# A change to a kernel

A Trainium2 kernel in raw Bass for eight cores. Each change is traced through the code before it is run; then its result is given, and at the end why.

## The inputs

From the reference program:

~~~python
kernel_name = 'mk_seq_preln_d1_jaxref_2048_0d474c'
def setup_inputs(seed: int = 0):
    np.random.seed(seed)
    _w = jnp.asarray
    def _L0_attn_setup():
        import jax, jax.numpy as jnp
        import numpy as np
        HID = 2048
        EXPAND = 2
        INTER = EXPAND * HID
        NH = 64
        HD = 64
        NG = 8
        SS = 128
        CK = 4
        CH = 256
        EPS = 1e-06
        CONV_DIM = INTER + 2 * NG * SS
        PROJ = INTER + CONV_DIM + NH
        B_SZ, SEQ = (2, 2048)
        def segment_sum(x):
            T = x.shape[-1]
            x = jnp.repeat(x[..., None], T, axis=-1)
            x = jnp.where(jnp.tril(jnp.ones((T, T), dtype=bool), k=-1), x, 0.0)
            s = jnp.cumsum(x, axis=-2)
            return jnp.where(jnp.tril(jnp.ones((T, T), dtype=bool), k=0), s, -jnp.inf)
        key = jax.random.key(seed)
        ks = jax.random.split(key, 6)
        sc = 0.02
        return {'input_states': jax.random.normal(ks[0], (B_SZ, SEQ, HID), dtype=jnp.float32), 'in_proj_w': jax.random.normal(ks[1], (HID, PROJ), dtype=jnp.float32) * sc, 'conv_w': jax.random.normal(ks[2], (CK, 1, CONV_DIM), dtype=jnp.float32) * sc, 'conv_b': jnp.zeros((CONV_DIM,), dtype=jnp.float32), 'dt_bias': jnp.ones((NH,), dtype=jnp.float32), 'A_log': jnp.log(jnp.arange(1, NH + 1, dtype=jnp.float32)), 'D': jnp.ones((NH,), dtype=jnp.float32), 'norm_w': jnp.ones((INTER,), dtype=jnp.float32), 'out_proj_w': jax.random.normal(ks[3], (INTER, HID), dtype=jnp.float32) * sc}
    _L0_attn_in = _L0_attn_setup()
    def _L0_ffn_setup():
        import jax, jax.numpy as jnp
        import numpy as np
        D_MODEL = 2048
        D_EXPERT = 8192
        EPS = 1e-08
        def ternary_quant(w):
            scale = jnp.mean(jnp.abs(w)) + EPS
            q = jnp.clip(jnp.round(w / scale), -1.0, 1.0) * scale
            return w + jax.lax.stop_gradient(q - w)
        key = jax.random.key(seed)
        k_x, k_up, k_gate, k_down = jax.random.split(key, 4)
        std_in = 1.0 / np.sqrt(D_MODEL)
        std_exp = 1.0 / np.sqrt(D_EXPERT)
        return {'x': jax.random.normal(k_x, (4, 2048, D_MODEL), dtype=jnp.float32), 'W_up': jax.random.normal(k_up, (D_EXPERT, D_MODEL), dtype=jnp.float32) * std_in, 'W_gate': jax.random.normal(k_gate, (D_EXPERT, D_MODEL), dtype=jnp.float32) * std_in, 'W_down': jax.random.normal(k_down, (D_MODEL, D_EXPERT), dtype=jnp.float32) * std_exp}
    _L0_ffn_in = _L0_ffn_setup()
    _d = {
        "L0_attn_input_states": _L0_attn_in["input_states"],
        "L0_attn_in_proj_w": _L0_attn_in["in_proj_w"],
        "L0_attn_conv_w": _L0_attn_in["conv_w"],
        "L0_attn_conv_b": _L0_attn_in["conv_b"],
        "L0_attn_dt_bias": _L0_attn_in["dt_bias"],
        "L0_attn_A_log": _L0_attn_in["A_log"],
        "L0_attn_D": _L0_attn_in["D"],
        "L0_attn_norm_w": _L0_attn_in["norm_w"],
        "L0_attn_out_proj_w": _L0_attn_in["out_proj_w"],
        "L0_ffn_W_up": _L0_ffn_in["W_up"],
        "L0_ffn_W_gate": _L0_ffn_in["W_gate"],
        "L0_ffn_W_down": _L0_ffn_in["W_down"],
    }
    _x0 = _d["L0_attn_input_states"]
    _d["L0_attn_input_states"] = jax.random.normal(jax.random.fold_in(jax.random.key(seed), 1), (8, 2048, 2048), dtype=_x0.dtype)
    del _x0
    return _d
~~~

## The kernel

This version passes the check below. Parts that the changes do not touch are left out, as marked.

~~~python
import numpy as np
import ml_dtypes
import concourse.bass as bass
import concourse.mybir as mybir
from contextlib import ExitStack
from concourse.bass_utils import run_bass_kernel_spmd
F32 = mybir.dt.float32
BF16 = mybir.dt.bfloat16
AF = mybir.ActivationFunctionType
ALU = mybir.AluOpType
AX = mybir.AxisListType
T = 2048
DM = 2048
INTER = 4096
NH, HDIM, NG, SSZ = 64, 64, 8, 128
CONV_DIM = 6144
PROJ = 10304
DE = 8192
EPS_LN = 1e-5
EPS_RMS = 1e-6
EPS_Q = 1e-8
NSLAB = 48
NW = 11
def make_consts():
    c = {}
    c["ident_b"] = np.eye(128, dtype=ml_dtypes.bfloat16)
    c["cums_pos"] = np.triu(np.ones((128, 128), np.float32))
    c["ones_f"] = np.ones((128, 128), np.float32)
    c["rev_strict"] = np.tril(np.ones((128, 128), np.float32), -1)
    c["mask_neg"] = (-1e30 * np.tril(np.ones((128, 128)), -1)).astype(ml_dtypes.bfloat16)
    ind = np.zeros((128, 8, 128), np.float32)
    for r in range(24):
        ind[r, r % 8] = 1.0
    c["head_ind"] = ind.reshape(128, 1024).astype(ml_dtypes.bfloat16)
    st = np.zeros((128, 128), np.float32)
    st[24:27] = -1.0
    c["minus_rows"] = st.astype(ml_dtypes.bfloat16)
    return c
class K:
    def __init__(self):
        self.nc = bass.Bass("TRN2", target_bir_lowering=False)
        self.ctx = ExitStack()
    def sb(self, name, cols, dt, rows=128):
        return self.ctx.enter_context(self.nc.sbuf_tensor(name, [rows, cols], dt))
    def sem(self, name):
        return self.ctx.enter_context(self.nc.semaphore(name))
    def vb(self, kb, cols):
        o = int(kb * 512)
        return self.M[:, o:o + cols]
    def vf(self, kb, cols):
        return self.vb(kb, 2 * cols).bitcast(F32)
    def build(self):
        nc = self.nc
        inp = lambda n, s, d=F32: nc.dram_tensor(n, list(s), d, kind="ExternalInput").ap()
        scr = lambda n, s, d: nc.dram_tensor(n, list(s), d, kind="Internal").ap()
# ... lines 56 to 63 left out
        const_in = [
            ("ident_b", 128, BF16, 128, None), ("eps128", 4, F32, 128, None),
            ("ones_f", 128, F32, 128, None),
            ("convw", NSLAB * 4, F32, 128, None), ("convb", NSLAB, F32, 128, None),
            ("mask_neg", 128, BF16, 128, None), ("dtb128", NH, F32, 128, 145.25),
            ("dcol", 32, F32, 128, None), ("nwcol", 32, F32, 128, None),
            ("cums_pos", 128, F32, 128, 144), ("rev_strict", 128, F32, 128, 144.5),
            ("alog128", NH, F32, 128, 145.5),
            ("minus_rows", 128, BF16, 128, 173), ("minus_rows", 128, BF16, 128, 173.25),
            ("head_ind", 1024, BF16, 128, 169), ("head_ind", 1024, BF16, 128, 171)]
        self.consts = []
        c, src = {}, {}
        for n, w, d, r, kb in const_in:
            if kb is None:
                c[n] = self.sb("c_" + n, w, d, r)[:, :]
            else:
                c[n] = self.vb(kb, w) if d == BF16 else self.vf(kb, w)
            if n not in src:
                src[n] = inp(n, (r, w), d)
            self.consts.append((c[n], src[n]))
        self.c = c
        self.out = nc.dram_tensor("out", [T, DM], F32, kind="ExternalOutput").ap()
        self.tern_s = scr("tern_s", (192, 128, 2048), BF16)
        self.wo_b = scr("wo_b", (INTER, DM), BF16)
        self.dec_s = scr("dec_s", (8, 2, 8, 3, 8, 128), BF16)
        self.eac_s = scr("eac_s", (8, 2, 8, 8, 128), BF16)
        self.tab_s = scr("tab_s", (8, 128, 3, 128), F32)
        self.ynT_s = scr("ynT_s", (16, 128, 32, 128), BF16)
        self.x1_s = scr("x1_s", (T, DM), F32)
        self.x2T_s = scr("x2T_s", (128, 8, 16, 128), BF16)
        self.c_expa = self.vf(145.75, NH)
        self.sums = self.sb("abs_sums", 256, F32)
        self.c_scal = self.sb("c_scal", 16, F32)
        self.st2 = self.sb("ln_stats", 80, F32)
        self.t1, self.t2 = self.vf(153, 1024), self.vf(157, 1024)
        self.wdt = self.vb(161, 1024)
        self.r1 = self.vf(165, 1024)
        self.tabs = [self.vf(o, 1024) for o in (196, 200, 161)]
        self.split = [self.vb(o, 1024) for o in (181, 183, 189, 191)]
        self.P = self.ctx.enter_context(nc.psum_tensor("pb", [128, 4096], F32))
        self.pb = [self.P[:, i * 512:(i + 1) * 512] for i in range(8)]
# ... lines 105 to 158 left out
        self.ctx.close()
        return nc
    def join(self, e):
        self.phase += 1
        e.drain().then_inc(self.s_phase, 1)
        e.wait_ge(self.s_phase, 5 * self.phase)
    def declare(self):
        s = self.sem
        self.s_const = s("const_landed")
        self.s_jl = [s("job_landed0"), s("job_landed1")]
        self.s_job = s("job_done")
        self.s_vl = s("vector_job_landed")
        self.s_vjob = s("vector_job_done")
        self.s_wow = [s("wo_written0"), s("wo_written1")]
        self.s_jd = [s(f"down_job_landed{i}") for i in range(4)]
        self.s_djob = s("down_job_done")
        self.s_red = s("sums_reduced")
        self.s_sum = s("sums_broadcast")
        self.s_scl = s("mean_done")
        self.s_scal = s("scales_ready")
        self.s_x = [s(f"x_landed{i}") for i in range(3)]
        self.s_lnst = s("ln1_stat_step")
        self.s_lnrs = s("ln1_rstd_step")
# ... lines 182 to 191 left out
        self.s_tg = [s("group_tables_landed0"), s("group_tables_landed1")]
        self.s_wl = [s(f"w_slab_landed{i}") for i in range(NW)]
        self.s_dn = s("slab_done")
        self.s_rel = s("slab_evicted")
# ... lines 196 to 200 left out
        self.s_dmm = s("decay_exponents_done")
        self.s_sm = [s("decay_rows_landed0"), s("decay_rows_landed1")]
        self.s_eac = [s("eac_landed0"), s("eac_landed1")]
        self.s_trd = s("chunk_evicted")
# ... lines 205 to 246 left out
    def act_consts(self, e):
        for dst, src in self.consts:
            e.dma_start(out=dst, in_=src).then_inc(self.s_const, 16)
        e.wait_ge(self.s_const, 16 * len(self.consts))
        e.activation(self.c_expa[:, :], self.c["alog128"], AF.Exp)
    def wtile(self, t):
        if t >= 128:
            return self.wd_in[t - 128]
        return (self.wg_in if t % 2 else self.wu_in)[t // 2]
    def x_buf(self, tt):
        return self.vf(112 + 8 * (tt % 3), 2048)
    def xl1(self, tt):
        return self.vb(136 + 4 * (tt % 2), 2048)
    def xlnT(self):
        return self.vb(0, 32768).rearrange("p (k c) -> p k c", k=16)
    def ln1_bank(self, tt, half):
        return self.pb[4 + 2 * (tt % 2) + half].bitcast(BF16)
# ... lines 264 to 288 left out
    def dve_ln1_evict(self, e, tt):
        e.wait_ge(self.s_lntr, 2 * tt + 1)
        e.tensor_copy(self.xlnT()[:, 0:8, tt * 128:(tt + 1) * 128],
                      self.ln1_bank(tt, 0).rearrange("p (k c) -> p k c", c=128)
                      ).then_inc(self.s_lnevV, 1)
# ... lines 294 to 319 left out
    def w_slot(self, s):
        return self.vb(64 + 4 * (s % NW), 2048)
    def feat(self, j):
        return self.feats()[:, j, :]
    def feats(self):
        return self.vb(112, 9216).rearrange("p (j c) -> p j c", j=6)
    def gates(self):
        return self.vb(130, 6144).rearrange("p (j c) -> p j c", j=4)
    def xc(self, v):
        o = 142 * 512 + 520 * (v % 6)
        return self.M[:, o:o + 517]
    def acc(self, v):
        return self.vf(148.25 + 2.0625 * (v % 2), 514)
    def at(self, kb, q, cols):
        w = cols * 2 / 1024
        return self.vb(kb + w * (q % 2), cols)
    def Ebuf(self, q):
        return self.at(153, q, 1024)
    def Mbuf(self, q):
        return self.at(157, q, 1024)
    def Chbuf(self, q):
        return self.at(161, q, 1024)
    def eac(self, q):
        return self.at(165, q, 1024)
    def mov(self, q):
        return self.at(169, q, 1024)
    def stat(self, q):
        return self.at(173, q, 128)
    def sc(self, q):
        return self.at(173.5, q, 128)
    def btm(self, q):
        return self.at(174, q, 128)
    def hsdt(self, q):
        return self.at(175, q, 1024)
    def hsdt_heads(self, q):
        return self.hsdt(q).rearrange("p (a x d) -> p a x d", a=4, x=4)[:, :, 0:4:3, :]
    def hsdec(self, q):
        return self.at(179, q, 512)
    def S32(self):
        return self.vf(181, 512)
    def Stmp(self):
        return self.vf(183, 512)
    def Spad(self, q):
        return self.at(185, q, 1024)
    def yf(self, q):
        return self.at(189, q, 512)
    def dhs(self, q):
        return self.at(191, q, 512)
    def hg(self, k, q):
        o = 384 * (q // 16 % 2) + 128 * k + q % 16 * 8
        return self.vf(193, 768)[:, o:o + 8]
    def wait_tables(self, e, q):
        e.wait_ge(self.s_tg[q // 16 % 2], 16 * (q // 32 + 1))
    def by_group(self, t):
        return t.rearrange("p (g c h) -> p c g h", g=8, c=16)
    def slabs_of(self, hf):
        return range(5 * hf, 5 * hf + 5)
    def steps_of(self, m, hf):
        return [q for q in (4 * m - 5 + 2 * hf, 4 * m - 4 + 2 * hf) if 0 <= q < 128]
    def pos(self, q):
        return q * 128 % 1536
    def n_upd(self, q):
        return 15 * (q // 16) + min(q % 16, 14) + 1
    def pe_dt(self, e):
        e.wait_ge(self.s_wdt, 16)
        for tt in range(16):
            for k in range(16):
                mm = e.matmul(self.pb[6 + tt // 8][:, (tt % 8) * 64:(tt % 8 + 1) * 64],
# ... lines 388 to 443 left out
    def sp_dt(self, e):
        for k in range(3):
            if k == 0:
                e.wait_ge(self.s_spt, 1)
            else:
                e.wait_ge(self.s_dtA, 3 + k)
            e.dma_start(out=self.tab_s.transpose([2, 1, 0, 3])[k],
                        in_=self.tabs[k].rearrange("p (g c) -> p g c", g=8)).then_inc(self.s_tab, 16)
        for k in (3, 0, 1, 2):
            if k == 3:
                e.wait_ge(self.s_dtA, 7)
            elif k:
                e.wait_ge(self.s_dtV, 4 + k)
            for cp in range(2):
                for g in range(8):
                    r = cp * 64 + g * 8
                    src = self.split[k][r:r + 8, :].rearrange("h (c l) -> h c l", c=8)
                    dst = self.eac_s[:, cp, g] if k == 3 else self.dec_s[:, cp, g, k]
                    e.dma_start(out=dst.transpose([1, 0, 2]), in_=src).then_inc(self.s_tab, 16)
        e.wait_ge(self.s_tab, 16 * 67)
    def pe_fused(self, e):
        e.wait_ge(self.s_dtA, 7)
        e.wait_ge(self.s_dtV, 4)
        for m in range(34):
            for hf in range(2):
                steps = self.steps_of(m, hf)
                for i, j in enumerate(self.slabs_of(hf)):
                    if m < 32:
                        self.pe_slab(e, m, j)
                    if i < 2:
                        for q in steps:
                            if (q - (4 * m - 5)) % 2 == i:
                                self.pe_x1(e, m, q)
                    for q in steps:
                        if i == 2 + 2 * ((q - (4 * m - 5)) % 2):
                            self.pe_x2(e, q)
    def pe_slab(self, e, m, j):
        n = 10 * m + j
        g, tb = divmod(m, 4)
        s = 10 * g + j
        w = self.w_slot(s)
        if tb == 0:
            e.wait_ge(self.s_wl[s % NW], 16 * (s // NW + 1))
        if n >= 3:
            e.wait_ge(self.s_rel, n - 2)
        for k in range(16):
            mm = e.matmul(self.pb[n % 3], w[:, k * 128:(k + 1) * 128],
                          self.xlnT()[:, k, tb * 512:(tb + 1) * 512],
                          start=(k == 0), stop=(k == 15))
        mm.then_inc(self.s_dn, 1)
    def tr_bank(self):
        return self.pb[3].bitcast(BF16)
    def scores(self):
        return self.pb[3][:, 320:448]
    def pe_x1(self, e, m, q):
        p = self.pos(q)
        e.wait_ge(self.s_sil, 6 * min(m, 32))
        if q:
            e.wait_ge(self.s_trd, 3 * q)
        for j in range(5):
            e.transpose(self.tr_bank()[:, j * 128:(j + 1) * 128], self.feat(j)[:, p:p + 128],
                        self.c["ident_b"])
        e.matmul(self.scores(), self.feat(4)[:, p:p + 128], self.feat(5)[:, p:p + 128],
                 start=True, stop=True).then_inc(self.s_x1, 1)
        e.wait_ge(self.s_sm[q % 2], 32 * (q // 2 + 1))
        if q:
            e.wait_ge(self.s_exp, q)
        for b in range(2):
            e.matmul(self.pb[4 + b].rearrange("p (h l) -> p h l", h=4), self.c["ident_b"],
                     self.c["mask_neg"].unsqueeze(1).broadcast_to([128, 4, 128]),
                     start=True, stop=False)
        for b in range(2):
            mm = e.matmul(self.pb[4 + b], self.stat(q), self.mov(q)[:, b * 512:(b + 1) * 512],
                          start=False, stop=True)
        mm.then_inc(self.s_dmm, 1)
    def pe_x2(self, e, q):
        c = q % 16
        e.wait_ge(self.s_dh, q + 1)
        e.wait_ge(self.s_m, q + 1)
        if q:
            e.wait_ge(self.s_yev, q)
        e.matmul(self.pb[6], self.c["ident_b"],
                 self.dhs(q), start=True, stop=False)
        if c:
            e.wait_ge(self.s_ch, q + 1)
            e.wait_ge(self.s_scast, self.n_upd(q - 1))
        for h in range(8):
            y = self.pb[6][:, (h // 2) * 128:(h // 2 + 1) * 128]
            mm = e.matmul(y, self.hsdt(q)[:, h * 128:(h + 1) * 128],
                          self.Mbuf(q)[:, h * 128:(h + 1) * 128], start=False,
                          stop=(c == 0 and h == 7))
            if c:
                mm = e.matmul(y, self.Spad(q)[:, h * 128:(h + 1) * 128],
                              self.Chbuf(q)[:, h * 128:(h + 1) * 128], start=False,
                              stop=(h == 7))
        mm.then_inc(self.s_y, 1)
        e.wait_ge(self.s_hdec, q + 1)
        if q:
            e.wait_ge(self.s_sadd, self.n_upd(q - 1))
        e.matmul(self.pb[7], self.btm(q), self.hsdec(q), start=True, stop=True
                 ).then_inc(self.s_x2, 1)
    def dve_fused(self, e):
        for i in range(2):
            e.memset(self.hsdt(i), 0.0)
            e.memset(self.Spad(i), 0.0).then_inc(self.s_clr, 1)
        for v in range(6):
            e.memset(self.xc(v), 0.0).then_inc(self.s_clr, 1)
        last = None
        for m in range(34):
            for hf in range(2):
                steps = self.steps_of(m, hf)
                if last is not None:
                    self.dve_y(e, last)
                if m + hf and m <= 32 and 6 * m + 3 * hf <= 192:
                    self.dve_conv(e, 6 * m + 3 * hf - 1)
                if steps:
                    self.dve_tr(e, steps[0])
                if m < 32:
                    self.dve_conv(e, 6 * m + 3 * hf)
                if steps:
                    self.dve_job(e, steps[0])
                for q in steps:
                    if q != steps[0]:
                        self.dve_tr(e, q)
                    self.dve_ch(e, q)
                    self.dve_m(e, q)
                if len(steps) == 2 or (steps and m == 33):
                    self.dve_y(e, steps[0])
                last = steps[1] if len(steps) == 2 else (steps[0] if steps and m < 33 else None)
                if m < 32:
                    self.dve_conv(e, 6 * m + 3 * hf + 1)
                if len(steps) == 2:
                    self.dve_job(e, steps[1])
    def conv_width(self, v):
        tb = v // 6 % 4
        return (2 if tb == 0 else 0), (514 if tb == 3 else 512)
    def cw(self, v, k):
        s = self.conv_slab(v)
        return self.c["convw"][:, s * 4 + k:s * 4 + k + 1]
    def conv_slab(self, v):
        g, j = v // 24, v % 6
        return 4 * g + j if j < 4 else 32 + 8 * (j - 4) + g
    def dve_conv(self, e, v):
        lo, hi = self.conv_width(v)
        x, a = self.xc(v), self.acc(v)
        e.wait_ge(self.s_tap, v + 1)
        for i, k in enumerate((0, 2, 3)):
            if i:
                e.wait_ge(self.s_cv, 4 * v + i)
            e.scalar_tensor_tensor(a[:, lo:hi], x[:, lo + k:hi + k], self.cw(v, k), a[:, lo:hi],
                                   ALU.mult, ALU.add).then_inc(self.s_cv, 1)
        if v // 6 % 4 == 3:
            e.memset(x[:, 0:3], 0.0).then_inc(self.s_cv, 1)
        else:
            e.tensor_copy(x[:, 0:3], x[:, 512:515]).then_inc(self.s_cv, 1)
    def dve_tr(self, e, q):
        e.wait_ge(self.s_x1, q + 1)
        if q >= 2:
            e.wait_ge(self.s_x2, q - 1)
        e.tensor_copy(self.sc(q), self.scores()).then_inc(self.s_trd, 1)
        e.tensor_copy(self.btm(q), self.tr_bank()[:, 512:640]).then_inc(self.s_trd, 1)
        self.wait_tables(e, q)
        e.tensor_tensor(self.hsdt_heads(q),
                        self.tr_bank()[:, 0:512].rearrange("p (a x d) -> p a x d", a=4, x=2),
                        self.hg(0, q).rearrange("p (a x) -> p a x", a=4).unsqueeze(3)
                        .broadcast_to([128, 4, 2, 64]), ALU.mult).then_inc(self.s_trd, 1)
    def dve_ch(self, e, q):
        p = self.pos(q)
        e.wait_ge(self.s_eac[q % 2], 16 * (q // 2 + 1))
        h8 = lambda t: t.rearrange("p (h l) -> p h l", h=8)
        e.tensor_tensor(h8(self.Chbuf(q)), h8(self.eac(q)),
                        self.feat(5)[:, p:p + 128].unsqueeze(1).broadcast_to([128, 8, 128]),
                        ALU.mult).then_inc(self.s_ch, 1)
    def dve_m(self, e, q):
        h8 = lambda t: t.rearrange("p (h l) -> p h l", h=8)
        e.wait_ge(self.s_exp, q + 1)
        e.wait_ge(self.s_trd, 3 * q + 1)
        e.tensor_tensor(h8(self.Mbuf(q)), h8(self.Ebuf(q)),
                        self.sc(q).unsqueeze(1).broadcast_to([128, 8, 128]), ALU.mult
                        ).then_inc(self.s_m, 1)
    def dve_y(self, e, q):
        p, c = self.pos(q), q % 16
        e.wait_ge(self.s_y, q + 1)
        e.wait_ge(self.s_rel, 10 * (q // 4 + 1))
        if q >= 2:
            e.wait_ge(self.s_yw[q % 2], 16 * (q // 2))
        e.tensor_tensor(self.yf(q).rearrange("p (j l) -> p j l", j=4),
                        self.pb[6].rearrange("p (j l) -> p j l", j=4),
                        self.gates()[:, :, p:p + 128], ALU.mult).then_inc(self.s_yev, 1)
        if c == 15:
            return
        e.wait_ge(self.s_x2, q + 1)
        if c:
            e.wait_ge(self.s_smul, q - q // 16 * 2)
            e.wait_ge(self.s_scast, self.n_upd(q - 1))
            e.tensor_add(self.S32(), self.Stmp(), self.pb[7]).then_inc(self.s_sadd, 1)
        else:
            if q:
                e.wait_ge(self.s_scast, self.n_upd(q - 1))
            e.tensor_copy(self.S32(), self.pb[7]).then_inc(self.s_sadd, 1)
    def act_fused(self, e):
        e.wait_ge(self.s_clr, 8)
        e.wait_ge(self.s_tab, 16 * 67)
        self.load_job(e, 0)
        last = None
        for m in range(34):
            for hf in range(2):
                steps = self.steps_of(m, hf)
                v, n = 6 * m + 3 * hf, 10 * m + 5 * hf
                if last is not None:
                    self.act_state(e, last)
                if m + hf and v <= 192:
                    self.act_silu(e, v - 1)
                job = 3 * (2 * m + hf)
                if m < 32:
                    self.act_job(e, job)
                    self.act_evict(e, v, n)
                for q in steps:
                    self.act_exp(e, q)
                if m < 32:
                    self.act_silu(e, v)
                    self.act_job(e, job + 1)
                    self.act_gate(e, n + 1)
                    self.act_evict(e, v + 1, n + 2)
                if len(steps) == 2:
                    self.act_state(e, steps[0])
                if m < 32:
                    self.act_silu(e, v + 1)
                    self.act_job(e, job + 2)
                    self.act_gate(e, n + 3)
                    self.store_wo(e, job + 2)
                    self.act_evict(e, v + 2, n + 4)
                last = steps[-1] if steps and m < 33 else None
        for i in range(2):
            e.wait_ge(self.s_wow[i], 16 * 32)
    def job_buf(self, i):
        return self.vf(196 + 4 * (i % 2), 1024)
    def job_out(self, i):
        return self.vb(196 + 4 * (i % 2), 1024)
    def wo_half(self, dram, w):
        return dram[w // 2 * 128:w // 2 * 128 + 128, w % 2 * 1024:w % 2 * 1024 + 1024]
    def sum_col(self, t, half):
        o = 128 * (t % 2) + t // 2 * 2 + half
        return self.sums[:, o:o + 1]
    def load_job(self, e, i):
        n, k = divmod(i, 3)
        if i > 4 and (i - 2) % 3 == 2:
            e.wait_ge(self.s_wow[i % 2], 16 * len([w for w in range(2, i - 1, 3) if w % 2 == i % 2]))
        src = self.wo_half(self.wo, n) if k == 2 else self.wtile(2 * n + k)[:, 0:1024]
        e.dma_start(out=self.job_buf(i), in_=src).then_inc(self.s_jl[i % 2], 16)
    def act_job(self, e, i):
        n, k = divmod(i, 3)
        e.wait_ge(self.s_jl[i % 2], 16 * (i // 2 + 1))
        if k < 2:
            e.activation(self.job_out(i), self.job_buf(i), AF.Abs,
                         accum_out=self.sum_col(2 * n + k, 0)).then_inc(self.s_job, 1)
        else:
            e.activation(self.job_out(i), self.job_buf(i), AF.Identity,
                         scale=self.c["nwcol"][:, n // 2:n // 2 + 1]).then_inc(self.s_job, 1)
        if i < 191:
            if i:
                e.wait_ge(self.s_job, i)
            self.load_job(e, i + 1)
    def store_wo(self, e, i):
        e.wait_ge(self.s_job, i + 1)
        e.dma_start(out=self.wo_half(self.wo_b, i // 3), in_=self.job_out(i)
                    ).then_inc(self.s_wow[i % 2], 16)
    def dve_job(self, e, q):
        e.wait_ge(self.s_vl, 16 * (q + 1))
        e.tensor_reduce(self.sum_col(q, 1), self.vf(108, 1024), axis=AX.X, op=ALU.add,
                        apply_absolute_value=True).then_inc(self.s_vjob, 1)
    def load_dve_job(self, e, q):
        if q:
            e.wait_ge(self.s_vjob, q)
        e.dma_start(out=self.vf(108, 1024), in_=self.wtile(q)[:, 1024:2048]).then_inc(self.s_vl, 16)
    def act_evict(self, e, v, n):
        s = self.conv_slab(v)
        lo, hi = self.conv_width(v)
        e.wait_ge(self.s_dn, n + 1)
        if v >= 6:
            e.wait_ge(self.s_cv, 4 * (v - 6) + 4)
        e.activation(self.xc(v)[:, 3:515], self.pb[n % 3], AF.Copy).then_inc(self.s_rel, 1)
        e.wait_ge(self.s_rel, n + 1)
        e.activation(self.acc(v)[:, lo:hi], self.xc(v)[:, lo + 1:hi + 1], AF.Identity,
                     scale=self.cw(v, 1), bias=self.c["convb"][:, s:s + 1]).then_inc(self.s_tap, 1)
    def act_silu(self, e, v):
        m, j = v // 6, v % 6
        lo, hi = self.conv_width(v)
        a = 512 * m - 2 + lo
        e.wait_ge(self.s_cv, 4 * v + 3)
        if m >= 3:
            e.wait_ge(self.s_x2, 4 * m - 8)
        if a % 1536 == 1534:
            e.activation(self.feat(j)[:, 1534:1536], self.acc(v)[:, lo:lo + 2], AF.Silu)
            lo, a = lo + 2, a + 2
        e.activation(self.feat(j)[:, a % 1536:a % 1536 + hi - lo], self.acc(v)[:, lo:hi], AF.Silu
                     ).then_inc(self.s_sil, 1)
    def act_gate(self, e, n):
        m, j = n // 10, (n % 10) // 2
        e.wait_ge(self.s_dn, n + 1)
        if m >= 3:
            e.wait_ge(self.s_yev, 4 * m - 8)
        p = 512 * m % 1536
        e.activation(self.gates()[:, self.gate_of(n % 10), p:p + 512], self.pb[n % 3], AF.Silu
                     ).then_inc(self.s_rel, 1)
    def gate_of(self, j):
        return (1, 3, 6, 8).index(j)
    def act_exp(self, e, q):
        e.wait_ge(self.s_dmm, q + 2)
        if q >= 2:
            e.wait_ge(self.s_m, q - 1)
        e.activation(self.Ebuf(q), self.P[:, 2048:3072], AF.Exp).then_inc(self.s_exp, 1)
    def act_state(self, e, q):
        if q % 16 == 15:
            return
        e.wait_ge(self.s_sadd, self.n_upd(q))
        e.activation(self.Spad(q + 1).rearrange("p (a x d) -> p a x d", a=4, x=4)[:, :, 0:4:3, :],
                     self.S32().rearrange("p (a x d) -> p a x d", a=4, x=2), AF.Copy
                     ).then_inc(self.s_scast, 1)
    def load_w(self, e, s):
        e.dma_start(out=self.w_slot(s), in_=self.wps[s]).then_inc(self.s_wl[s % NW], 16)
    def pool_ln1(self, e):
        e.dma_start(out=self.wdt, in_=self.wdt_in).then_inc(self.s_wdt, 16)
        for s in range(NW):
            if s in (0, 3):
                e.wait_ge(self.s_lnx, 8 + 5 * (s // 3))
            self.load_w(e, s)
    def pool_fused(self, e):
        e.wait_ge(self.s_tab, 16 * 67)
        for m in range(34):
            for hf in range(2):
                for q in self.steps_of(m, hf):
                    first = (q - (4 * m - 5)) % 2 == 0
                    if first:
                        self.pool_smult(e, q)
                    self.pool_step(e, m, q)
                    if not first:
                        self.pool_smult(e, q)
                if m % 4 == 3 and m < 32:
                    for j in self.slabs_of(hf):
                        s = 10 * (m // 4) + j + NW
                        if s < 80:
                            e.wait_ge(self.s_dn, 10 * m + j + 1)
                            self.load_w(e, s)
    def pool_step(self, e, m, q):
        p, g = self.pos(q), q // 16
        e.wait_ge(self.s_sil, 6 * min(m, 32))
        if q >= 2:
            e.wait_ge(self.s_x2, q - 1)
        e.tensor_tensor(self.dhs(q).rearrange("p (j l) -> p j l", j=4),
                        self.feats()[:, 0:4, p:p + 128],
                        self.c["dcol"][:, 4 * g:4 * g + 4].unsqueeze(2).broadcast_to([128, 4, 128]),
                        ALU.mult).then_inc(self.s_dh, 1)
        e.wait_ge(self.s_trd, 3 * q + 3)
        self.wait_tables(e, q)
        e.tensor_tensor(self.hsdec(q).rearrange("p (a x d) -> p a x d", a=4, x=2),
                        self.hsdt_heads(q),
                        self.hg(1, q).rearrange("p (a x) -> p a x", a=4).unsqueeze(3)
                        .broadcast_to([128, 4, 2, 64]), ALU.mult).then_inc(self.s_hdec, 1)
    def pool_smult(self, e, q):
        c = q % 16
        if c in (0, 15):
            return
        e.wait_ge(self.s_sadd, self.n_upd(q - 1))
        self.wait_tables(e, q)
        e.tensor_tensor(self.Stmp().rearrange("p (h d) -> p h d", h=8),
                        self.S32().rearrange("p (h d) -> p h d", h=8),
                        self.hg(2, q).unsqueeze(2).broadcast_to([128, 8, 64]),
                        ALU.mult).then_inc(self.s_smul, 1)
    def sp_fused(self, e):
        self.load_tables(e, 0)
        for i in range(2):
            self.load_step(e, i)
        self.load_dve_job(e, 0)
        for q in range(128):
            if q < 127:
                self.load_dve_job(e, q + 1)
            e.wait_ge(self.s_yev, q + 1)
            e.dma_start(out=self.ynT_s[q % 16][:, q // 16 * 4:q // 16 * 4 + 4, :],
                        in_=self.yf(q).rearrange("p (j l) -> p j l", j=4)
                        ).then_inc(self.s_yw[q % 2], 16)
            if q + 2 < 128:
                self.load_step(e, q + 2)
            if q % 16 == 3 and q < 112:
                e.wait_ge(self.s_x2, q // 16 * 16)
                self.load_tables(e, q // 16 + 1)
        for i in range(2):
            e.wait_ge(self.s_yw[i], 16 * 64)
    def load_tables(self, e, g):
        e.dma_start(out=self.vf(193, 768)[:, 384 * (g % 2):384 * (g % 2) + 384],
                    in_=self.tab_s[g].rearrange("p k c -> p (k c)")).then_inc(self.s_tg[g % 2], 16)
    def load_step(self, e, q):
        g, c = divmod(q, 16)
        if q >= 2:
            e.wait_ge(self.s_dmm, q)
            e.wait_ge(self.s_ch, q - 1)
        e.dma_start(out=self.stat(q)[0:24, :],
                    in_=self.dec_s[c // 2, c % 2, g].rearrange("k h l -> (k h) l")).then_inc(self.s_sm[q % 2], 16)
        e.dma_start(out=self.mov(q)[24:27, :],
                    in_=self.dec_s[c // 2, c % 2, g].rearrange("k h l -> k (h l)")).then_inc(self.s_sm[q % 2], 16)
        e.dma_start(out=self.eac(q),
                    in_=self.eac_s[c // 2, c % 2, g].rearrange("h l -> (h l)").unsqueeze(0)
                    .broadcast_to([128, 1024])).then_inc(self.s_eac[q % 2], 16)
    def wo_slab(self, k):
        return self.vb(4 * k, 2048)
    def yn_buf(self, tt):
        return self.vb(176 + 8 * (tt % 2), 4096)
    def xr_buf(self, tt):
        return self.vf(160 + 8 * (tt % 2), 2048)
    def xl2(self):
        return self.vb(192, 2048)
    def xT(self):
        return self.vb(128, 16384).rearrange("p (t k c) -> p t k c", t=8, k=16)
    def x2_stage(self, tt):
        return self.xT()[:, tt % 2]
    def x2_dst(self, tt):
        return self.x2_stage(tt) if tt < 8 else self.xT()[:, tt - 8]
    def tok(self, dram, tt):
        r = (tt + 8) % 16 * 128
        return dram[r:r + 128, :]
    def wait_x2_free(self, e, tt):
        if tt >= 8:
            for i in range(2):
                e.wait_ge(self.s_x2w[i], 16 * 4)
        elif tt >= 2:
            e.wait_ge(self.s_x2w[tt % 2], 16 * (tt // 2))
    def sp_out(self, e):
# ... lines 871 to 880 left out
    def gram(self, tt):
        return self.pb[5][:, (tt % 2) * 128:(tt % 2 + 1) * 128]
    def pe_out_mm(self, e, u, k):
        tt, db = divmod(u, 4)
        y = self.yn_buf(tt)[:, k * 128:(k + 1) * 128]
        mm = e.matmul(self.pb[u % 5], y, self.wo_slab(k)[:, db * 512:(db + 1) * 512],
# ... lines 887 to 889 left out
        if db == 0:
            mm = e.matmul(self.gram(tt), y, y, start=(k == 0 and tt != 1),
                          stop=(k == 31 and tt != 0))
            if k == 31:
                mm.then_inc(self.s_gram, 1)
    def pe_out(self, e):
        for k in range(32):
            e.wait_ge(self.s_wo[k], 16)
            for u in range(5):
                if k == 0 and u % 4 == 0:
                    e.wait_ge(self.s_yn[u // 4], 16)
                self.pe_out_mm(e, u, k)
# ... lines 902 to 904 left out
        for u in range(5, 64):
            tt, db = divmod(u, 4)
            e.wait_ge(self.s_oadd, u - 4)
            if db == 0:
# ... lines 909 to 912 left out
            if db == 2:
                if tt >= 2:
                    e.wait_ge(self.s_oevV, tt - 1)
                    e.wait_ge(self.s_oevA, tt - 1)
                else:
                    e.wait_ge(self.s_scal, 1)
                self.pe_ln2_transpose(e, tt - 1, self.pt)
# ... lines 920 to 965 left out
    def dve_ln2_evict(self, e, tt, banks):
        e.wait_ge(self.s_otr, 2 * tt + 1)
        self.wait_x2_free(e, tt)
        e.tensor_copy(self.x2_dst(tt)[:, 0:8, :], banks[0].rearrange("p (k c) -> p k c", c=128)
                      ).then_inc(self.s_oevV, 1)
    def act_ln2_evict(self, e, tt, banks):
        e.wait_ge(self.s_otr, 2 * tt + 2)
        self.wait_x2_free(e, tt)
        e.activation(self.x2_dst(tt)[:, 8:16, :], banks[1].rearrange("p (k c) -> p k c", c=128),
                     AF.Copy).then_inc(self.s_oevA, 1)
# ... lines 976 to 1034 left out
    def ring(self, t):
        return self.vb(160 + 4 * (t % 4), 2048)
    def w_stage(self, t):
        return self.vf(176 + 8 * (t % 2), 2048)
    def h(self, es):
        return self.vb(2 * es, 1024)
    def x1_piece(self, v):
        return self.vf(196 + 2 * (v % 4), 512)
    def up_banks(self, n):
        return 4 * ((n + 1) % 2)
# ... lines 1045 to 1165 left out
    def dve_ffn(self, e):
        for half in range(2):
# ... lines 1168 to 1176 left out
            for m in range(32):
                db, g8 = divmod(m, 8)
                if half == 0 and m < 31:
                    self.quantise(e, 130 + 2 * m)
                    self.quantise(e, 131 + 2 * m)
# ... lines 1182 to 1189 left out
    def out_piece(self, dram, v):
        half, db, j = v // 32, v // 8 % 4, v % 8
        r = half * 1024 + (j + 4) % 8 * 128
        return dram[r:r + 128, db * 512:(db + 1) * 512]
# ... lines 1194 to 1198 left out
    def down_buf(self, i):
        return self.vf((152, 156, 196, 200)[i % 4], 1024)
    def load_down_job(self, e, i):
        e.dma_start(out=self.down_buf(i),
                    in_=self.wd_in[i // 2][:, i % 2 * 1024:i % 2 * 1024 + 1024]
                    ).then_inc(self.s_jd[i % 4], 16)
    def act_down_jobs(self, e, part):
        for i in range(128 * part // 40, 128 * (part + 1) // 40):
            e.wait_ge(self.s_jd[i % 4], 16 * (i // 4 + 1))
            e.activation(self.down_buf(i).bitcast(BF16)[:, 0:1024], self.down_buf(i), AF.Abs,
                         accum_out=self.sums[:, i:i + 1]).then_inc(self.s_djob, 1)
            if i and i + 3 < 128:
                e.wait_ge(self.s_djob, i)
                self.load_down_job(e, i + 3)
    def act_ffn(self, e):
        for half in range(2):
            for n in range(64):
                b = self.up_banks(n)
                e.wait_ge(self.s_umm, 64 * half + n + 1)
                e.activation(self.h(n), self.P[:, b * 512:(b + 2) * 512], AF.Silu,
                             scale=self.c_scal[:, 7:8]).then_inc(self.s_usil, 1)
                if half == 0 and n == 3:
                    self.act_scales(e, 2, 3, self.pb[self.up_banks(4) + 2])
            if half == 0:
# ... lines 1223 to 1235 left out
def slabs(w):
    w = np.asarray(w, np.float32).reshape(64, 128, 16, 128)
    return np.ascontiguousarray(w.transpose(0, 3, 2, 1)).reshape(64, 128, 2048)
def pieces(w):
    w = np.asarray(w, np.float32).T.reshape(16, 4, 128, 4, 512)
    return np.ascontiguousarray(w.transpose(3, 0, 2, 1, 4)).reshape(64, 128, 2048)
def in_slabs(w):
    w = np.asarray(w, np.float32)
    cols = []
    for g in range(NG):
        hs = [INTER + g * 512 + j * 128 for j in range(4)]
        gate = [g * 512 + j * 128 for j in range(4)]
        bc = [2 * INTER + g * 128, 2 * INTER + NG * SSZ + g * 128]
        cols += [hs[0], gate[0], hs[1], gate[1], hs[2], hs[3], gate[2], bc[0], gate[3], bc[1]]
    s = np.stack([w[:, o:o + 128] for o in cols]).reshape(80, 16, 128, 128)
    return np.ascontiguousarray(s.transpose(0, 2, 1, 3)).reshape(80, 128, 2048)
def prep_base(L0_attn_in_proj_w, L0_attn_conv_w, L0_attn_conv_b, L0_attn_dt_bias,
              L0_attn_A_log, L0_attn_D, L0_attn_norm_w, L0_attn_out_proj_w,
              L0_ffn_W_up, L0_ffn_W_gate, L0_ffn_W_down):
    rep = lambda v: np.ascontiguousarray(
        np.repeat(np.asarray(v, np.float32)[None, :], 128, 0))
    by_slab = lambda v, n: np.ascontiguousarray(np.asarray(v, np.float32).reshape(n, 128).T)
    convw = np.ascontiguousarray(
        np.asarray(L0_attn_conv_w, np.float32)[:, 0, :].reshape(4, NSLAB, 128)
        .transpose(2, 1, 0).reshape(128, NSLAB * 4))
    wdt = np.asarray(L0_attn_in_proj_w, np.float32)[:, PROJ - NH:].reshape(16, 128, NH)
    base = {
        "wps": in_slabs(L0_attn_in_proj_w),
        "wdt": np.ascontiguousarray(wdt.transpose(1, 0, 2)).reshape(128, 16 * NH),
        "convw": convw, "convb": by_slab(L0_attn_conv_b, NSLAB),
        "dtb128": rep(L0_attn_dt_bias), "alog128": rep(L0_attn_A_log),
        "dcol": by_slab(np.repeat(np.asarray(L0_attn_D, np.float32), HDIM), 32),
        "nwcol": by_slab(L0_attn_norm_w, 32),
        "wo": np.asarray(L0_attn_out_proj_w, np.float32),
        "wu": slabs(L0_ffn_W_up), "wg": slabs(L0_ffn_W_gate), "wd": pieces(L0_ffn_W_down),
    }
    base["eps128"] = np.ascontiguousarray(np.repeat(
        np.array([[EPS_Q, EPS_LN, EPS_RMS, 1.0]], np.float32), 128, 0))
    base.update(make_consts())
    return base
# ... lines 1276 to 1288 left out
~~~

## The check

Each version is built for the chip and then run in the instruction-level simulator with its race detector on. The run must end, and the outputs must be finite and agree with the reference within bounds. A version can fail by a data race, a semaphore race, a deadlock, NaN or inf, wrong values, a read of memory that it has not written, or a refusal by the build. The simulator fills memory that was never written with NaN and refuses most reads of bytes that still belong to an earlier tile.

## Change 1, to the kernel above

~~~diff
--- before.py
+++ after.py
@@ -20,7 +20,7 @@
 EPS_RMS = 1e-6
 EPS_Q = 1e-8
 NSLAB = 48
-NW = 11
+NW = 10
 def make_consts():
     c = {}
     c["ident_b"] = np.eye(128, dtype=ml_dtypes.bfloat16)
@@ -165,11 +165,11 @@
     def declare(self):
         s = self.sem
         self.s_const = s("const_landed")
-        self.s_jl = [s("job_landed0"), s("job_landed1")]
+        self.s_jl = [s(f"job_landed{i}") for i in range(3)]
         self.s_job = s("job_done")
         self.s_vl = s("vector_job_landed")
         self.s_vjob = s("vector_job_done")
-        self.s_wow = [s("wo_written0"), s("wo_written1")]
+        self.s_wow = s("wo_written")
         self.s_jd = [s(f"down_job_landed{i}") for i in range(4)]
         self.s_djob = s("down_job_done")
         self.s_red = s("sums_reduced")
@@ -375,7 +375,8 @@
     def slabs_of(self, hf):
         return range(5 * hf, 5 * hf + 5)
     def steps_of(self, m, hf):
-        return [q for q in (4 * m - 5 + 2 * hf, 4 * m - 4 + 2 * hf) if 0 <= q < 128]
+        return [(i, q) for i, q in enumerate(range(4 * m - 5 + 2 * hf, 4 * m - 3 + 2 * hf))
+                if 0 <= q < 128]
     def pos(self, q):
         return q * 128 % 1536
     def n_upd(self, q):
@@ -466,17 +467,19 @@
         e.wait_ge(self.s_dtV, 4)
         for m in range(34):
             for hf in range(2):
-                steps = self.steps_of(m, hf)
+                steps = dict(self.steps_of(m, hf))
+                ahead = dict(self.steps_of(m, hf + 2))
                 for i, j in enumerate(self.slabs_of(hf)):
                     if m < 32:
                         self.pe_slab(e, m, j)
-                    if i < 2:
-                        for q in steps:
-                            if (q - (4 * m - 5)) % 2 == i:
-                                self.pe_x1(e, m, q)
-                    for q in steps:
-                        if i == 2 + 2 * ((q - (4 * m - 5)) % 2):
-                            self.pe_x2(e, q)
+                    if i < 2 and i in steps:
+                        self.pe_x1(e, m, steps[i])
+                    if i == 2 and 0 in steps:
+                        self.pe_x2(e, steps[0])
+                    if 2 <= i < 4 and i - 2 in ahead:
+                        self.pe_decay(e, ahead[i - 2])
+                    if i == 4 and 1 in steps:
+                        self.pe_x2(e, steps[1])
     def pe_slab(self, e, m, j):
         n = 10 * m + j
         g, tb = divmod(m, 4)
@@ -505,6 +508,7 @@
                         self.c["ident_b"])
         e.matmul(self.scores(), self.feat(4)[:, p:p + 128], self.feat(5)[:, p:p + 128],
                  start=True, stop=True).then_inc(self.s_x1, 1)
+    def pe_decay(self, e, q):
         e.wait_ge(self.s_sm[q % 2], 32 * (q // 2 + 1))
         if q:
             e.wait_ge(self.s_exp, q)
@@ -551,29 +555,31 @@
         last = None
         for m in range(34):
             for hf in range(2):
-                steps = self.steps_of(m, hf)
+                steps = dict(self.steps_of(m, hf))
+                v = 6 * m + 3 * hf
                 if last is not None:
                     self.dve_y(e, last)
-                if m + hf and m <= 32 and 6 * m + 3 * hf <= 192:
-                    self.dve_conv(e, 6 * m + 3 * hf - 1)
-                if steps:
+                if 0 in steps:
                     self.dve_tr(e, steps[0])
+                    self.dve_ch(e, steps[0])
+                    self.dve_m(e, steps[0])
                 if m < 32:
-                    self.dve_conv(e, 6 * m + 3 * hf)
-                if steps:
+                    self.dve_conv(e, v)
+                if 0 in steps:
                     self.dve_job(e, steps[0])
-                for q in steps:
-                    if q != steps[0]:
-                        self.dve_tr(e, q)
-                    self.dve_ch(e, q)
-                    self.dve_m(e, q)
-                if len(steps) == 2 or (steps and m == 33):
+                if 1 in steps:
+                    self.dve_tr(e, steps[1])
+                    self.dve_ch(e, steps[1])
+                    self.dve_m(e, steps[1])
+                if 0 in steps:
                     self.dve_y(e, steps[0])
-                last = steps[1] if len(steps) == 2 else (steps[0] if steps and m < 33 else None)
                 if m < 32:
-                    self.dve_conv(e, 6 * m + 3 * hf + 1)
-                if len(steps) == 2:
+                    self.dve_conv(e, v + 1)
+                if 1 in steps:
                     self.dve_job(e, steps[1])
+                if m < 32:
+                    self.dve_conv(e, v + 2)
+                last = steps.get(1)
     def conv_width(self, v):
         tb = v // 6 % 4
         return (2 if tb == 0 else 0), (514 if tb == 3 else 512)
@@ -644,42 +650,47 @@
     def act_fused(self, e):
         e.wait_ge(self.s_clr, 8)
         e.wait_ge(self.s_tab, 16 * 67)
-        self.load_job(e, 0)
+        for i in range(3):
+            self.load_job(e, i)
         last = None
         for m in range(34):
             for hf in range(2):
-                steps = self.steps_of(m, hf)
-                v, n = 6 * m + 3 * hf, 10 * m + 5 * hf
+                steps, ahead = dict(self.steps_of(m, hf)), dict(self.steps_of(m, hf + 2))
+                v, n, job = 6 * m + 3 * hf, 10 * m + 5 * hf, 3 * (2 * m + hf)
+                if m < 32:
+                    self.act_evict(e, v, n)
                 if last is not None:
                     self.act_state(e, last)
-                if m + hf and v <= 192:
-                    self.act_silu(e, v - 1)
-                job = 3 * (2 * m + hf)
                 if m < 32:
                     self.act_job(e, job)
-                    self.act_evict(e, v, n)
-                for q in steps:
-                    self.act_exp(e, q)
-                if m < 32:
+                    self.act_gate(e, n + 1)
+                    if 0 < job:
+                        self.load_job(e, job + 2)
                     self.act_silu(e, v)
-                    self.act_job(e, job + 1)
-                    self.act_gate(e, n + 1)
                     self.act_evict(e, v + 1, n + 2)
-                if len(steps) == 2:
+                    self.load_job(e, job + 3)
+                if 0 in ahead:
+                    self.act_exp(e, ahead[0])
+                if 0 in steps:
                     self.act_state(e, steps[0])
                 if m < 32:
+                    self.act_job(e, job + 1)
+                    self.act_evict(e, v + 2, n + 3)
+                    self.load_job(e, job + 4)
+                if 1 in ahead:
+                    self.act_exp(e, ahead[1])
+                if m < 32:
+                    self.act_job(e, job + 2)
+                    self.act_gate(e, n + 4)
+                    self.store_wo(e, job + 2)
                     self.act_silu(e, v + 1)
-                    self.act_job(e, job + 2)
-                    self.act_gate(e, n + 3)
-                    self.store_wo(e, job + 2)
-                    self.act_evict(e, v + 2, n + 4)
-                last = steps[-1] if steps and m < 33 else None
-        for i in range(2):
-            e.wait_ge(self.s_wow[i], 16 * 32)
+                    self.act_silu(e, v + 2)
+                last = steps.get(1)
+        e.wait_ge(self.s_wow, 16 * 64)
     def job_buf(self, i):
-        return self.vf(196 + 4 * (i % 2), 1024)
+        return self.vf((104, 196, 200)[i % 3], 1024)
     def job_out(self, i):
-        return self.vb(196 + 4 * (i % 2), 1024)
+        return self.vb((104, 196, 200)[i % 3], 1024)
     def wo_half(self, dram, w):
         return dram[w // 2 * 128:w // 2 * 128 + 128, w % 2 * 1024:w % 2 * 1024 + 1024]
     def sum_col(self, t, half):
@@ -687,27 +698,27 @@
         return self.sums[:, o:o + 1]
     def load_job(self, e, i):
         n, k = divmod(i, 3)
-        if i > 4 and (i - 2) % 3 == 2:
-            e.wait_ge(self.s_wow[i % 2], 16 * len([w for w in range(2, i - 1, 3) if w % 2 == i % 2]))
+        if n >= 64:
+            return
+        if k == 2 and n:
+            e.wait_ge(self.s_wow, 16 * n)
+        elif n:
+            e.wait_ge(self.s_job, i - 2)
         src = self.wo_half(self.wo, n) if k == 2 else self.wtile(2 * n + k)[:, 0:1024]
-        e.dma_start(out=self.job_buf(i), in_=src).then_inc(self.s_jl[i % 2], 16)
+        e.dma_start(out=self.job_buf(i), in_=src).then_inc(self.s_jl[k], 16)
     def act_job(self, e, i):
         n, k = divmod(i, 3)
-        e.wait_ge(self.s_jl[i % 2], 16 * (i // 2 + 1))
+        e.wait_ge(self.s_jl[k], 16 * (n + 1))
         if k < 2:
             e.activation(self.job_out(i), self.job_buf(i), AF.Abs,
                          accum_out=self.sum_col(2 * n + k, 0)).then_inc(self.s_job, 1)
         else:
             e.activation(self.job_out(i), self.job_buf(i), AF.Identity,
                          scale=self.c["nwcol"][:, n // 2:n // 2 + 1]).then_inc(self.s_job, 1)
-        if i < 191:
-            if i:
-                e.wait_ge(self.s_job, i)
-            self.load_job(e, i + 1)
     def store_wo(self, e, i):
         e.wait_ge(self.s_job, i + 1)
         e.dma_start(out=self.wo_half(self.wo_b, i // 3), in_=self.job_out(i)
-                    ).then_inc(self.s_wow[i % 2], 16)
+                    ).then_inc(self.s_wow, 16)
     def dve_job(self, e, q):
         e.wait_ge(self.s_vl, 16 * (q + 1))
         e.tensor_reduce(self.sum_col(q, 1), self.vf(108, 1024), axis=AX.X, op=ALU.add,
@@ -747,7 +758,7 @@
         e.activation(self.gates()[:, self.gate_of(n % 10), p:p + 512], self.pb[n % 3], AF.Silu
                      ).then_inc(self.s_rel, 1)
     def gate_of(self, j):
-        return (1, 3, 6, 8).index(j)
+        return (1, 4, 6, 9).index(j)
     def act_exp(self, e, q):
         e.wait_ge(self.s_dmm, q + 2)
         if q >= 2:
@@ -772,12 +783,11 @@
         e.wait_ge(self.s_tab, 16 * 67)
         for m in range(34):
             for hf in range(2):
-                for q in self.steps_of(m, hf):
-                    first = (q - (4 * m - 5)) % 2 == 0
-                    if first:
+                for i, q in self.steps_of(m, hf):
+                    if i == 0:
                         self.pool_smult(e, q)
                     self.pool_step(e, m, q)
-                    if not first:
+                    if i:
                         self.pool_smult(e, q)
                 if m % 4 == 3 and m < 32:
                     for j in self.slabs_of(hf):
@@ -813,8 +823,11 @@
     def sp_fused(self, e):
         self.load_tables(e, 0)
         for i in range(2):
-            self.load_step(e, i)
+            self.load_decays(e, i)
+            self.load_eac(e, i)
         self.load_dve_job(e, 0)
+        for q in range(2, 4):
+            self.load_decays(e, q)
         for q in range(128):
             if q < 127:
                 self.load_dve_job(e, q + 1)
@@ -823,7 +836,9 @@
                         in_=self.yf(q).rearrange("p (j l) -> p j l", j=4)
                         ).then_inc(self.s_yw[q % 2], 16)
             if q + 2 < 128:
-                self.load_step(e, q + 2)
+                self.load_eac(e, q + 2)
+            if q + 4 < 128:
+                self.load_decays(e, q + 4)
             if q % 16 == 3 and q < 112:
                 e.wait_ge(self.s_x2, q // 16 * 16)
                 self.load_tables(e, q // 16 + 1)
@@ -832,15 +847,20 @@
     def load_tables(self, e, g):
         e.dma_start(out=self.vf(193, 768)[:, 384 * (g % 2):384 * (g % 2) + 384],
                     in_=self.tab_s[g].rearrange("p k c -> p (k c)")).then_inc(self.s_tg[g % 2], 16)
-    def load_step(self, e, q):
+    def load_decays(self, e, q):
         g, c = divmod(q, 16)
         if q >= 2:
             e.wait_ge(self.s_dmm, q)
+        e.dma_start(out=self.stat(q)[0:24, :],
+                    in_=self.dec_s[c // 2, c % 2, g].rearrange("k h l -> (k h) l")
+                    ).then_inc(self.s_sm[q % 2], 16)
+        e.dma_start(out=self.mov(q)[24:27, :],
+                    in_=self.dec_s[c // 2, c % 2, g].rearrange("k h l -> k (h l)")
+                    ).then_inc(self.s_sm[q % 2], 16)
+    def load_eac(self, e, q):
+        g, c = divmod(q, 16)
+        if q >= 2:
             e.wait_ge(self.s_ch, q - 1)
-        e.dma_start(out=self.stat(q)[0:24, :],
-                    in_=self.dec_s[c // 2, c % 2, g].rearrange("k h l -> (k h) l")).then_inc(self.s_sm[q % 2], 16)
-        e.dma_start(out=self.mov(q)[24:27, :],
-                    in_=self.dec_s[c // 2, c % 2, g].rearrange("k h l -> k (h l)")).then_inc(self.s_sm[q % 2], 16)
         e.dma_start(out=self.eac(q),
                     in_=self.eac_s[c // 2, c % 2, g].rearrange("h l -> (h l)").unsqueeze(0)
                     .broadcast_to([128, 1024])).then_inc(self.s_eac[q % 2], 16)
@@ -1246,7 +1266,7 @@
         hs = [INTER + g * 512 + j * 128 for j in range(4)]
         gate = [g * 512 + j * 128 for j in range(4)]
         bc = [2 * INTER + g * 128, 2 * INTER + NG * SSZ + g * 128]
-        cols += [hs[0], gate[0], hs[1], gate[1], hs[2], hs[3], gate[2], bc[0], gate[3], bc[1]]
+        cols += [hs[0], gate[0], hs[1], hs[2], gate[1], hs[3], gate[2], bc[0], bc[1], gate[3]]
     s = np.stack([w[:, o:o + 128] for o in cols]).reshape(80, 16, 128, 128)
     return np.ascontiguousarray(s.transpose(0, 2, 1, 3)).reshape(80, 128, 2048)
 def prep_base(L0_attn_in_proj_w, L0_attn_conv_w, L0_attn_conv_b, L0_attn_dt_bias,
~~~

### Trace

1. The diff, hunk by hunk.
 - `NW = 10`: the slab ring is 64 to 104 KiB, with ten `s_wl` semaphores.
 - `declare`: `s_jl` becomes three semaphores, `s_wow` one.
 - `steps_of` now yields (index, q) pairs.
 - `pe_fused`: `ahead = steps_of(m, hf + 2)`, and `pe_decay` is split out of `pe_x1` and issued at i = 2, 3 (banks 4 and 5, `s_dmm`).
 - `dve_fused`: new order of `dve_tr`, `dve_ch`, `dve_m`, `dve_y` and the convolutions.
 - `act_fused`: new order; `act_exp` runs on `ahead`; jobs use three buffers at 104, 196, 200.
 - `load_job`, `act_job`, `store_wo`: waits on `s_job` and the single `s_wow`.
 - `gate_of`: positions 1, 4, 6, 9.
 - `pool_fused`: pair unpacking only.
 - `sp_fused`: `load_decays` four steps ahead, `load_eac` two ahead.
 - `in_slabs`: column order of the slabs.

2. Slab order. `cols` is now hs0, gate0, hs1, hs2, gate1, hs3, gate2, B, C, gate3. Gates lie at 1, 4, 6, 9, which agrees with `gate_of`. In half 0, ACT evicts n, n+2, n+3 (hs0, hs1, hs2) and gates n+1 and n+4. In half 1, n=5: evicts 5, 7, 8 (hs3, B, C) and gates 6, 9. The order of `s_rel` increments is 0,1,2,3,4, then 5,6,7,8,9: consistent with `wait_ge(self.s_rel, n - 2)`.

3. Slab ring. With ten slots, slab s + 10 takes slot s % 10, and Pool waits `s_dn >= 10*m + j + 1` with m % 4 == 3, the last use of slab s. The freed range 104 to 108 KiB becomes job buffer 0; `dve_job` uses 108 to 112. No overlap is printed.

4. Job buffers. `load_job(0..2)` precede the loop. `load_job(3)` follows `act_job(0)` and waits `s_job >= 1`; `load_job(4)` waits `s_job >= 2`, after job 1. `load_job(5)` is issued in the next half with `0 < job` (job = 3, i = 5, k = 2, n = 1), waiting `s_wow >= 16`, the store of job 2. Buffer 2 is then free. At the end, jobs 192 and up return by `n >= 64`, and 64 stores give 16 * 64. Each store is waited for before the next load of its buffer, so the single `s_wow` has one store in flight at a time.

5. Which steps `ahead` holds. `steps_of(m, hf)` covers `range(4*m-5+2*hf, 4*m-3+2*hf)`.
 - m=0, hf=0: steps none; ahead is range(-1, 1), so {1: 0}.
 - m=0, hf=1: steps none; ahead is range(1, 3), so {0: 1, 1: 2}.
 - m=1, hf=0: steps {1: 0}; ahead {0: 3, 1: 4}.
 So the exponents run two halves, four steps, ahead of the step they serve, while `Ebuf` has two slots.

6. Counts on the decay semaphores. `act_exp(q)` waits `s_dmm >= q + 2`. In the kernel before the change `pe_x1(q+1)` itself waited `s_exp >= q + 1`, so the passing code implies one earlier increment of `s_dmm` in a left-out line. With that one, exp(q) waits for decay q, and `load_decays(q)` with `s_dmm >= q` waits for decay q-2. Loads 0 to 3 are all issued before the q loop of `sp_fused`, so decays 0, 1 and 2 find their rows.

7. Is `Ebuf` free when exp runs that early? `act_exp(q)` has `if q >= 2: e.wait_ge(self.s_m, q - 1)`: exp(2) needs `s_m >= 1`, which is `dve_m(0)`. The overwrite is therefore guarded, and the question moves to whether `dve_m(0)` can run by then.

8. ACT by hand, m=0.
 - hf=0: v=0, n=0. Evict 0, job 0, gate 1, silu(0), evict 2, job load, no ahead[0], job 1, evict 3, job load, exp(0), job 2, gate 4, store, silu(1), silu(2). PE issues decay(0) at i=3, so exp(0) proceeds.
 - hf=1: v=3, n=5. Evict 5, job 3, gate 6, load, silu(3), evict 7, load, exp(1). exp(1) needs decay(1), issued by PE at i=2 after slab 7, with `s_exp >= 1` met. Then job 4, evict 8, load, exp(2). Only after exp(2) come job 5, gate 9, store, silu(4), silu(5).
 At exp(2), `s_sil` is 4 (silu 0, 1, 2, 3).

9. Who supplies `s_m >= 1`. DVE at m=0 has no steps and runs conv 0 to 5; conv 5 has its `s_tap` of 6 from evict 8. At m=1, hf=0 steps = {1: 0}: `0 in steps` is false, `last` is None, conv(6) comes next. It waits `s_tap >= 7`, an eviction that ACT issues at m=1, after exp(2). Already that blocks DVE behind ACT. Even past it, `dve_tr(0)` waits `s_x1 >= 1`, and `dve_m(0)` follows it.

10. Who supplies `s_x1 >= 1`. PE at m=1, hf=0 runs slab n=10 (`s_rel >= 8`) and n=11 (`s_rel >= 9`). ACT has released slabs 0 to 8, nine increments, so both pass. Then i=1 gives `pe_x1(e, 1, 0)`, whose first line is `e.wait_ge(self.s_sil, 6 * min(m, 32))`, that is 6. `s_sil` stands at 4, since silu(4) and silu(5) lie behind exp(2) on ACT.

11. Can another increment open the circle? `s_sil` rises only in `act_silu`, `s_m` only in `dve_m`, `s_tap` only in `act_evict`, among the printed lines. The previous order had exp(2) in the half that handles step 2, so it never met this. ACT's queue is strict FIFO, as the Trainium skill's PSUM page states for ScalarE, VectorE and GpSimdE; nothing behind exp(2) can pass its wait. The circle is ACT exp(2) → DVE `dve_m(0)` → (conv(6) on ACT's evict, and `s_x1` on PE) → silu(5) on ACT.

12. Could anything fail earlier? Before exp(2), the new accesses are job buffers 104, 196, 200. The range from 196 held `tabs`, and ACT waits `s_tab >= 16 * 67` before loading, covering the stores that read them. Buffer 104 has no other printed tenant in this phase. `mov(0)` and `stat(0)` are reloaded for q=2 only after `s_dmm >= 2`, decay 0. `Ebuf(0)` and `Ebuf(1)` take exp 0 and 1 with no earlier `dve_m` reading them. Banks 4 and 5 are handed over by `s_exp` and `s_dmm`. No race shows in these first trips.

13. Weighing. The stop is certain on every schedule, because each edge of the circle is a queue order or a printed wait, and it comes in the first token block. Left-out lines in the other phases do not touch it. The forecast is a deadlock: ACT waits for `s_m >= 1` at exp(2) while PE waits for `s_sil >= 6` and DVE for `s_tap >= 7`.

Verdict before the run: it deadlocks (chance of passing: 3 in 100).

### Result

The version deadlocked.

~~~text
DeadlockException: Deadlock detected!
simulate(): machine quiescent with 5 timeline(s) still parked — deadlock:
  Core 0: ACT waits for DVE, DVE waits for ACT.
  Core 0: ACT is stuck at I-33499 (EventSemaphore, just before kernel.py:766): m_done (Sem160) is 0 and must be >= 1. DVE I-27169 (TensorTensor, kernel.py:627) would add 1, but comes 16 instructions after I-27153, where DVE is stuck; 127 more instructions would add to it.
  Core 0: DVE is stuck at I-27153 (EventSemaphore, just before kernel.py:599): conv_tap_done (Sem147) is 6 and must be >= 7. ACT I-33515 (Activation, kernel.py:738) would add 1, but comes 16 instructions after I-33499, where ACT is stuck; 185 more instructions would add to it.
  Core 0: PE is stuck at I-848 (EventSemaphore, just before kernel.py:507): conv_silu_done (Sem149) is 4 and must be >= 6. ACT I-33508 (Activation, kernel.py:750) would add 1, but comes 9 instructions after I-33499, where ACT is stuck; 187 more instructions would add to it.
  Core 0: SP is stuck at I-39988 (EventSemaphore, just before kernel.py:729): vector_job_done (Sem107) is 0 and must be >= 1. DVE I-27178 (TensorReduce, kernel.py:724) would add 1, but comes 25 instructions after I-27153, where DVE is stuck; 127 more instructions would add to it.
  Core 0: PL is stuck at I-38179 (EventSemaphore, just before kernel.py:803): conv_silu_done (Sem149) is 4 and must be >= 6. ACT I-33508 (Activation, kernel.py:750) would add 1, but comes 9 instructions after I-33499, where ACT is stuck; 187 more instructions would add to it.
~~~

## Trying a fix

Steps 5 and 8 to 11 found this: ACT's parked wait `m_done` 0 of 1 is exp(2), DVE's `conv_tap_done` 6 of 7 is conv(6), PE's `conv_silu_done` 4 of 6 is `pe_x1(0)`. Two `Ebuf` slots permit one half of lead; PE and ACT must agree.

~~~diff
--- before.py
+++ after.py
@@ -469,5 +469,5 @@
             for hf in range(2):
                 steps = dict(self.steps_of(m, hf))
-                ahead = dict(self.steps_of(m, hf + 2))
+                ahead = dict(self.steps_of(m, hf + 1))
                 for i, j in enumerate(self.slabs_of(hf)):
                     if m < 32:
@@ -656,5 +656,5 @@
         for m in range(34):
             for hf in range(2):
-                steps, ahead = dict(self.steps_of(m, hf)), dict(self.steps_of(m, hf + 2))
+                steps, ahead = dict(self.steps_of(m, hf)), dict(self.steps_of(m, hf + 1))
                 v, n, job = 6 * m + 3 * hf, 10 * m + 5 * hf, 3 * (2 * m + hf)
                 if m < 32:
~~~

With `hf + 1`, exp(2) moves to m=1, hf=0, after silu(5), where PE issues `pe_x1(0)` and DVE `dve_m(0)`. In general exp(a+3) waits for `dve_m(a+1)` of its own half, and SP's four-step lead supplies decay(a+3) its rows. The tail still serves step 127 once. The remaining risk is a race in the reordered convolutions or job buffers that the early stop hid; the printed waits appear to cover both. Chance of passing: 87 in 100.

The patched version passed the check.

The run confirms that the order finishes with correct values and no reported race; the patched version was not run on a chip. The patch cures the circle in both places that used the two-half lookahead, adds no wait, and keeps the decay products and exponents one half ahead. It gives up the second half of lookahead. The other hunks passed only together, so none is proven alone. The printed lines show no further place to mend.

## Why change 1 failed

Work moved forward on an in-order queue may wait only for producers that need nothing behind it on that queue. The rule comes from the code's waits, with the strict FIFO that the Trainium skill's PSUM page gives for ScalarE and VectorE. Before the change `act_exp(q)` stood in the half of step q itself, so the activations that led to the multiply of step q - 2 were already issued ahead of it. A chip would hang likewise (not run).

The trace in hindsight. The trace's forecast was right, and steps 8 to 11 decided it. Step 5's "two halves, four steps, ahead" holds and pointed to the line at fault; step 9's "Already that blocks DVE behind ACT" is what the message reports. One wording in step 10 is off: the quoted wait is the first wait of `pe_x1`, not its first line, which is `p = self.pos(q)`; nothing turns on it. Step 6 rested on an inferred `s_dmm` increment in left-out lines; ACT got past exp(0) and exp(1), which fits it. Step 12's view of early races was settled by the first run only as far as that run went; the patched version passed the whole check.

To carry over. When work is issued further ahead on an in-order engine, list the waits inside the moved instruction and check that each one's producer does not need an instruction now behind it on that same queue; compare the lookahead with the number of buffer slots.
